# First-tile attention schedule: timing of the softmax sum and normalisation on VectorE, and the window of filler matmuls on TensorE

A Trainium2 kernel in raw Bass, reviewed for correctness before it was run.

## The reference

~~~python
import numpy as np
import jax
import jax.numpy as jnp
def _softmax(x, axis=-1):
    return jax.nn.softmax(x, axis=axis)
def _gelu(x):
    return jax.nn.gelu(x, approximate=True)
def _silu(x):
    return jax.nn.silu(x)
def _sigmoid(x):
    return jax.nn.sigmoid(x)
def _layernorm(x, axis=-1, eps=1e-05):
    m = jnp.mean(x, axis=axis, keepdims=True)
    v = jnp.var(x, axis=axis, keepdims=True)
    return (x - m) / jnp.sqrt(v + eps)
def _scatter_add(tgt, idx, src, axis=0):
    return tgt.at[idx].add(src)
def _segment_sum(src, seg, n):
    return jax.ops.segment_sum(src, seg, n)
kernel_name = 'mk_conv_attn_hybrid_d2_conv_nhwc256_r4_432037'
def setup_inputs(seed: int=0):
    np.random.seed(seed)
    _w = jnp.asarray
    def _rec_inputs():
        import jax
        import jax.numpy as jnp
        _gk = jax.random.key(seed)
        x = -0.0002928 + 1 * jax.random.normal(jax.random.fold_in(_gk, 1), (4, 16, 16, 64), jnp.float32)
        return x
    x = _rec_inputs()
    def _L0_conv_setup():
        import jax, jax.numpy as jnp
        import numpy as np
        from jax import lax
        K_SIZE = 3
        STRIDE = 1
        PADDING = 1
        def _dcnv2(x, offset_w, offset_b, dcn_weight):
            k, stride, padding = (K_SIZE, STRIDE, PADDING)
            N, H, W, C = x.shape
            kk = k * k
            om = lax.conv_general_dilated(x, offset_w, window_strides=(stride, stride), padding='SAME', dimension_numbers=('NHWC', 'HWIO', 'NHWC')) + offset_b
            offset = om[..., :2 * kk]
            mask = jax.nn.sigmoid(om[..., 2 * kk:])
            oH = (H + 2 * padding - (k - 1)) // stride
            oW = (W + 2 * padding - (k - 1)) // stride
            pad_x = jnp.pad(x, ((0, 0), (padding, padding + 1), (padding, padding + 1), (0, 0)))
            base_y = jnp.arange(oH, dtype=x.dtype) * stride + padding
            base_x = jnp.arange(oW, dtype=x.dtype) * stride + padding
            kr = jnp.arange(k, dtype=x.dtype) - (k - 1) / 2.0
            inner_y = jnp.repeat(kr, k)
            inner_x = jnp.tile(kr, k)
            off_yx = offset.reshape(N, oH, oW, kk, 2)
            pos_y = base_y[None, :, None, None] + inner_y[None, None, None, :] + off_yx[..., 0]
            pos_x = base_x[None, None, :, None] + inner_x[None, None, None, :] + off_yx[..., 1]
            pos_y = jnp.clip(pos_y, 0.0, H + 2 * padding - 1.0)
            pos_x = jnp.clip(pos_x, 0.0, W + 2 * padding - 1.0)
            y1 = jnp.floor(pos_y)
            x1 = jnp.floor(pos_x)
            y1i = y1.astype(jnp.int32)
            x1i = x1.astype(jnp.int32)
            y2i = y1i + 1
            x2i = x1i + 1
            gather = jax.vmap(lambda px, yi, xi: px[yi, xi])
            v1 = gather(pad_x, y1i, x1i)
            v2 = gather(pad_x, y1i, x2i)
            v3 = gather(pad_x, y2i, x1i)
            v4 = gather(pad_x, y2i, x2i)
            lh = (pos_y - y1)[..., None]
            lw = (pos_x - x1)[..., None]
            hh = 1.0 - lh
            hw = 1.0 - lw
            value = (hh * hw * v1 + hh * lw * v2 + lh * hw * v3 + lh * lw * v4) * mask[..., None]
            value = jnp.transpose(value, (0, 1, 2, 4, 3)).reshape(N, oH, oW, C * kk)
            w = jnp.transpose(dcn_weight, (1, 2, 3, 0)).reshape(C * kk, -1)
            return jnp.einsum('nhwc,cf->nhwf', value, w)
        key = jax.random.key(seed)
        k1, k2, k3 = jax.random.split(key, 3)
        x = jax.random.normal(k1, (4, 16, 16, 64), dtype=jnp.float32)
        offset_w = jax.random.normal(k2, (3, 3, 64, 27), dtype=jnp.float32) * 0.01
        offset_b = jnp.zeros((1, 1, 1, 27), dtype=jnp.float32)
        dcn_weight = jax.random.normal(k3, (64, 64, 3, 3), dtype=jnp.float32) * 0.02
        return {'x': x, 'offset_w': offset_w, 'offset_b': offset_b, 'dcn_weight': dcn_weight}
    _L0_conv_all = _L0_conv_setup()
    _L0_conv_in = {k: v for k, v in _L0_conv_all.items() if k in ('offset_w', 'offset_b', 'dcn_weight')}
    del _L0_conv_all
    def _L1_attn_setup():
        import jax, jax.numpy as jnp
        import numpy as np
        H = 8
        HD = 32
        LN_EPS = 1e-05
        def _layernorm(x, g, b):
            m = jnp.mean(x, axis=-1, keepdims=True)
            v = jnp.mean(jnp.square(x - m), axis=-1, keepdims=True)
            return (x - m) * jax.lax.rsqrt(v + LN_EPS) * g + b
        key = jax.random.key(seed)
        ks = jax.random.split(key, 8)
        D, DFF = (64, 256)
        B, N = (8, 512)
        s = 0.02
        return {'x': jax.random.normal(ks[0], (B, N, D), jnp.float32), 'w_qkv': jax.random.normal(ks[1], (3 * H * HD, D), jnp.float32) * s, 'w_out': jax.random.normal(ks[2], (D, H * HD), jnp.float32) * s, 'b_out': jnp.zeros((D,), jnp.float32), 'w1': jax.random.normal(ks[3], (DFF, D), jnp.float32) * s, 'wv': jax.random.normal(ks[4], (DFF, D), jnp.float32) * s, 'w2': jax.random.normal(ks[5], (D, DFF), jnp.float32) * s, 'ln1_g': jnp.ones((D,), jnp.float32), 'ln1_b': jnp.zeros((D,), jnp.float32), 'ln2_g': jnp.ones((D,), jnp.float32), 'ln2_b': jnp.zeros((D,), jnp.float32)}
    _L1_attn_all = _L1_attn_setup()
    _L1_attn_in = {k: v for k, v in _L1_attn_all.items() if k in ('w_qkv', 'w_out', 'b_out', 'w1', 'wv', 'w2', 'ln1_g', 'ln1_b', 'ln2_g', 'ln2_b')}
    del _L1_attn_all
    def _L1_ffn_setup():
        import jax, jax.numpy as jnp
        import numpy as np
        from jax import lax
        key = jax.random.key(seed)
        B, T, I, H = (16, 512, 64, 64)
        ks = jax.random.split(key, 13)
        s = 1.0 / np.sqrt(H)
        def w(k, shape):
            return jax.random.uniform(k, shape, jnp.float32, -s, s)
        return {'x': jax.random.normal(ks[0], (B, T, I), jnp.float32), 'U_i': w(ks[1], (I, H)), 'V_i': w(ks[2], (H, H)), 'b_i': w(ks[3], (H,)), 'U_f': w(ks[4], (I, H)), 'V_f': w(ks[5], (H, H)), 'b_f': w(ks[6], (H,)), 'U_c': w(ks[7], (I, H)), 'V_c': w(ks[8], (H, H)), 'b_c': w(ks[9], (H,)), 'U_o': w(ks[10], (I, H)), 'V_o': w(ks[11], (H, H)), 'b_o': w(ks[12], (H,))}
    _L1_ffn_all = _L1_ffn_setup()
    _L1_ffn_in = {k: v for k, v in _L1_ffn_all.items() if k in ('U_i', 'V_i', 'b_i', 'U_f', 'V_f', 'b_f', 'U_c', 'V_c', 'b_c', 'U_o', 'V_o', 'b_o')}
    del _L1_ffn_all
    return {'x': x, 'L0_conv_offset_w': _L0_conv_in['offset_w'], 'L0_conv_offset_b': _L0_conv_in['offset_b'], 'L0_conv_dcn_weight': _L0_conv_in['dcn_weight'], 'L1_attn_w_qkv': _L1_attn_in['w_qkv'], 'L1_attn_w_out': _L1_attn_in['w_out'], 'L1_attn_b_out': _L1_attn_in['b_out'], 'L1_attn_w1': _L1_attn_in['w1'], 'L1_attn_wv': _L1_attn_in['wv'], 'L1_attn_w2': _L1_attn_in['w2'], 'L1_attn_ln1_g': _L1_attn_in['ln1_g'], 'L1_attn_ln1_b': _L1_attn_in['ln1_b'], 'L1_attn_ln2_g': _L1_attn_in['ln2_g'], 'L1_attn_ln2_b': _L1_attn_in['ln2_b'], 'L1_ffn_U_i': _L1_ffn_in['U_i'], 'L1_ffn_V_i': _L1_ffn_in['V_i'], 'L1_ffn_b_i': _L1_ffn_in['b_i'], 'L1_ffn_U_f': _L1_ffn_in['U_f'], 'L1_ffn_V_f': _L1_ffn_in['V_f'], 'L1_ffn_b_f': _L1_ffn_in['b_f'], 'L1_ffn_U_c': _L1_ffn_in['U_c'], 'L1_ffn_V_c': _L1_ffn_in['V_c'], 'L1_ffn_b_c': _L1_ffn_in['b_c'], 'L1_ffn_U_o': _L1_ffn_in['U_o'], 'L1_ffn_V_o': _L1_ffn_in['V_o'], 'L1_ffn_b_o': _L1_ffn_in['b_o']}
def reference(x, L0_conv_offset_w, L0_conv_offset_b, L0_conv_dcn_weight, L1_attn_w_qkv, L1_attn_w_out, L1_attn_b_out, L1_attn_w1, L1_attn_wv, L1_attn_w2, L1_attn_ln1_g, L1_attn_ln1_b, L1_attn_ln2_g, L1_attn_ln2_b, L1_ffn_U_i, L1_ffn_V_i, L1_ffn_b_i, L1_ffn_U_f, L1_ffn_V_f, L1_ffn_b_f, L1_ffn_U_c, L1_ffn_V_c, L1_ffn_b_c, L1_ffn_U_o, L1_ffn_V_o, L1_ffn_b_o):
    import jax
    import jax.numpy as jnp
    def _L0_conv_ref(x, offset_w, offset_b, dcn_weight):
        import jax, jax.numpy as jnp
        import numpy as np
        from jax import lax
        K_SIZE = 3
        STRIDE = 1
        PADDING = 1
        def _dcnv2(x, offset_w, offset_b, dcn_weight):
            k, stride, padding = (K_SIZE, STRIDE, PADDING)
            N, H, W, C = x.shape
            kk = k * k
            om = lax.conv_general_dilated(x, offset_w, window_strides=(stride, stride), padding='SAME', dimension_numbers=('NHWC', 'HWIO', 'NHWC')) + offset_b
            offset = om[..., :2 * kk]
            mask = jax.nn.sigmoid(om[..., 2 * kk:])
            oH = (H + 2 * padding - (k - 1)) // stride
            oW = (W + 2 * padding - (k - 1)) // stride
            pad_x = jnp.pad(x, ((0, 0), (padding, padding + 1), (padding, padding + 1), (0, 0)))
            base_y = jnp.arange(oH, dtype=x.dtype) * stride + padding
            base_x = jnp.arange(oW, dtype=x.dtype) * stride + padding
            kr = jnp.arange(k, dtype=x.dtype) - (k - 1) / 2.0
            inner_y = jnp.repeat(kr, k)
            inner_x = jnp.tile(kr, k)
            off_yx = offset.reshape(N, oH, oW, kk, 2)
            pos_y = base_y[None, :, None, None] + inner_y[None, None, None, :] + off_yx[..., 0]
            pos_x = base_x[None, None, :, None] + inner_x[None, None, None, :] + off_yx[..., 1]
            pos_y = jnp.clip(pos_y, 0.0, H + 2 * padding - 1.0)
            pos_x = jnp.clip(pos_x, 0.0, W + 2 * padding - 1.0)
            y1 = jnp.floor(pos_y)
            x1 = jnp.floor(pos_x)
            y1i = y1.astype(jnp.int32)
            x1i = x1.astype(jnp.int32)
            y2i = y1i + 1
            x2i = x1i + 1
            gather = jax.vmap(lambda px, yi, xi: px[yi, xi])
            v1 = gather(pad_x, y1i, x1i)
            v2 = gather(pad_x, y1i, x2i)
            v3 = gather(pad_x, y2i, x1i)
            v4 = gather(pad_x, y2i, x2i)
            lh = (pos_y - y1)[..., None]
            lw = (pos_x - x1)[..., None]
            hh = 1.0 - lh
            hw = 1.0 - lw
            value = (hh * hw * v1 + hh * lw * v2 + lh * hw * v3 + lh * lw * v4) * mask[..., None]
            value = jnp.transpose(value, (0, 1, 2, 4, 3)).reshape(N, oH, oW, C * kk)
            w = jnp.transpose(dcn_weight, (1, 2, 3, 0)).reshape(C * kk, -1)
            return jnp.einsum('nhwc,cf->nhwf', value, w)
        return _dcnv2(x, offset_w, offset_b, dcn_weight)
    def _L1_attn_ref(x, w_qkv, w_out, b_out, w1, wv, w2, ln1_g, ln1_b, ln2_g, ln2_b):
        import jax, jax.numpy as jnp
        import numpy as np
        H = 8
        HD = 32
        LN_EPS = 1e-05
        def _layernorm(x, g, b):
            m = jnp.mean(x, axis=-1, keepdims=True)
            v = jnp.mean(jnp.square(x - m), axis=-1, keepdims=True)
            return (x - m) * jax.lax.rsqrt(v + LN_EPS) * g + b
        B, N, D = x.shape
        scale = HD ** (-0.5)
        qkv = x @ w_qkv.T
        q, k, v = jnp.split(qkv, 3, axis=-1)
        def to_heads(t):
            return t.reshape(B, N, H, HD).transpose(0, 2, 1, 3)
        q, k, v = (to_heads(q), to_heads(k), to_heads(v))
        sim = jnp.einsum('bhid,bhjd->bhij', q, k) * scale
        attn = jax.nn.softmax(sim, axis=-1)
        o = jnp.einsum('bhij,bhjd->bhid', attn, v)
        o = o.transpose(0, 2, 1, 3).reshape(B, N, H * HD)
        y = o @ w_out.T + b_out
        x1 = _layernorm(y + x, ln1_g, ln1_b)
        ff = jax.nn.gelu(y @ w1.T, approximate=False) * (y @ wv.T)
        ff = ff @ w2.T
        return _layernorm(ff + x1, ln2_g, ln2_b)
    def _L1_ffn_ref(x, U_i, V_i, b_i, U_f, V_f, b_f, U_c, V_c, b_c, U_o, V_o, b_o):
        import jax, jax.numpy as jnp
        import numpy as np
        from jax import lax
        B, T, _ = x.shape
        H = U_i.shape[1]
        xt = jnp.swapaxes(x, 0, 1)
        xi = xt @ U_i + b_i
        xf = xt @ U_f + b_f
        xg = xt @ U_c + b_c
        xo = xt @ U_o + b_o
        h0 = jnp.zeros((B, H), x.dtype)
        c0 = jnp.zeros((B, H), x.dtype)
        def step(carry, xs):
            h, c = carry
            xi_t, xf_t, xg_t, xo_t = xs
            i_t = jax.nn.sigmoid(xi_t + h @ V_i)
            f_t = jax.nn.sigmoid(xf_t + h @ V_f)
            g_t = jnp.tanh(xg_t + h @ V_c)
            o_t = jax.nn.sigmoid(xo_t + h @ V_o)
            c_new = h * c + i_t * g_t
            h_new = o_t * jnp.tanh(c_new)
            return ((h_new, c_new), h_new)
        (_, _), hs = lax.scan(step, (h0, c0), (xi, xf, xg, xo))
        return jnp.swapaxes(hs, 0, 1)
    def _gn(v, G=32, eps=1e-05):
        B_, H_, W_, C_ = v.shape
        g = v.reshape(B_, H_, W_, G, C_ // G)
        m = jnp.mean(g, axis=(1, 2, 4), keepdims=True)
        s = jnp.var(g, axis=(1, 2, 4), keepdims=True)
        return ((g - m) / jnp.sqrt(s + eps)).reshape(v.shape)
    def _ln_c(v, eps=1e-06):
        m = jnp.mean(v, axis=-1, keepdims=True)
        s = jnp.var(v, axis=-1, keepdims=True)
        return (v - m) / jnp.sqrt(s + eps)
    def _ln_t(v, eps=1e-05):
        m = jnp.mean(v, axis=-1, keepdims=True)
        s = jnp.var(v, axis=-1, keepdims=True)
        return (v - m) / jnp.sqrt(s + eps)
    def _to_tokens(v):
        B_, H_, W_, C_ = v.shape
        return v.reshape(B_, H_ * W_, C_)
    def _from_tokens(t, like):
        return t.reshape(like.shape)
    x = x + _L0_conv_ref(_gn(x), L0_conv_offset_w, L0_conv_offset_b, L0_conv_dcn_weight)
    t = _to_tokens(x)
    t = t + _L1_attn_ref(_ln_t(t), L1_attn_w_qkv, L1_attn_w_out, L1_attn_b_out, L1_attn_w1, L1_attn_wv, L1_attn_w2, L1_attn_ln1_g, L1_attn_ln1_b, L1_attn_ln2_g, L1_attn_ln2_b)
    t = t + _L1_ffn_ref(_ln_t(t), L1_ffn_U_i, L1_ffn_V_i, L1_ffn_b_i, L1_ffn_U_f, L1_ffn_V_f, L1_ffn_b_f, L1_ffn_U_c, L1_ffn_V_c, L1_ffn_b_c, L1_ffn_U_o, L1_ffn_V_o, L1_ffn_b_o)
    x = _from_tokens(t, x)
    return x
_drawn_inputs = setup_inputs
def setup_inputs(seed=0):
    import zlib
    import numpy as np
    out = dict(_drawn_inputs(seed))
    spreads = {'L0_conv_offset_b': (0.0, 0.1),
     'L1_attn_b_out': (0.0, 0.1),
     'L1_attn_ln1_g': (1.0, 0.2),
     'L1_attn_ln1_b': (0.0, 0.1),
     'L1_attn_ln2_g': (1.0, 0.2),
     'L1_attn_ln2_b': (0.0, 0.1)}
    factors = {'L1_attn_w_qkv': 8.0,
     'L1_attn_w_out': 8.0,
     'L1_attn_w1': 8.0,
     'L1_attn_wv': 8.0,
     'L1_attn_w2': 8.0,
     'L1_ffn_U_i': 3.742,
     'L1_ffn_V_i': 8.0,
     'L1_ffn_b_i': 8.0,
     'L1_ffn_V_c': 7.553,
     'L1_ffn_b_c': 6.356,
     'L1_ffn_U_o': 3.56,
     'L1_ffn_V_o': 8.0,
     'L1_ffn_b_o': 8.0}
    for name, (base, spread) in spreads.items():
        noise = np.random.default_rng([zlib.crc32(name.encode()), seed]).standard_normal(out[name].shape)
        drawn = base * np.exp(spread * noise) if base else spread * noise
        out[name] = jnp.asarray(drawn.astype(out[name].dtype))
    for name, factor in factors.items():
        out[name] = (out[name] * factor).astype(out[name].dtype)
    return out
~~~

## The kernel before

This version passed the check below.

Parts that the change does not touch are left out, as marked.

~~~python
from contextlib import ExitStack
import numpy as np
import concourse.bass as bass
from concourse import mybir
F32 = mybir.dt.float32
BF16 = mybir.dt.bfloat16
ALU = mybir.AluOpType
ACT = mybir.ActivationFunctionType
AX = mybir.AxisListType
P = 128
B, SIDE, C = 4, 16, 64
N = SIDE * SIDE
TAPS = 9
OFFS = 3 * TAPS
OFFS2 = 2 * OFFS
ZC = TAPS * C // 2
HALVES = N // P
NHEADS, HD = 8, 32
HG = NHEADS * HD // P
HPG = NHEADS // HG
DFF = 256
FT = DFF // P
TT = 32
NT = N // TT
STEPS = TT
HC = C // 2
RING = 2 * STEPS
HATS_AT = 3
BATCH = 3
SLOTS = 2 * BATCH
FIRST = EXP_TABLE = -3
QUERIES = -2
BLOCKS = (-2, -1, 0, 2)
HEADS = (12, 20)
GELU_TABLE = 19
PROJECT = 20
PROJECTED = 21
WIDEN = 22
GELU = 23
NARROW = 25
NARROWED = 26
STATS = (22, 26, 28)
AGGR = (23, 26, 28)
CENTRED = (24, 27)
SCALED = (24, 28, 29)
CELL_INPUT = 30
CELL_READY = 31
LEAD = 32
OUT_LAG = 1
GN_EPS = LN_EPS = 1e-5
COLS_LOAD = 4608
COLS_GROUPS = 4096
COLS_LN = 5632
COLS_TURN = 256
COLS_TURNED = 2048
NS_STEP = 820
NS_FILL = 54
NS_TABLE = 900
MOST = 3 * 512
COLS_EARLY = 512
NS_SCORES, NS_TURN, NS_WEIGH, NS_QUERIES = 535, 274, 290, 480
NS_PROJECT, NS_WIDEN, NS_NARROW, NS_INPUT, NS_PRELOAD, NS_STATES = 430, 545, 420, 140, 600, 210
K_ID, K_PAIR = 0, P
K_BASE = K_PAIR + P
K_GRID = K_BASE + HALVES * TAPS * 2
K_END = K_GRID + SIDE
CW_OW, CW_OB = 0, TAPS * OFFS2
CW_END = CW_OB + 1
AW_QKV, AW_OUT, AW_W1, AW_WV = 0, 768, 768 + HG * C, 768 + HG * C + DFF
AW_W2 = AW_WV + DFF
AW_BO = AW_W2 + FT * C
AW_END = AW_BO + 1
LW_V, LW_U, LW_END = 0, 3 * C, 6 * C
VEC_BO, VEC_G1, VEC_B1, VEC_G2, VEC_B2 = range(5)
def hybrid_kernel(nc, x_fm2, x_fm, conv_w, dcn_w, attn_w, lstm_w, vecs, consts, out):
    ctx = ExitStack()
    with ctx:
        def sb(name, shape, dt=F32):
            return ctx.enter_context(nc.sbuf_tensor(name, shape, dt))
        def bank(name):
            return ctx.enter_context(nc.psum_tensor(name, [P, 512], F32))
        def sem(name):
            return ctx.enter_context(nc.semaphore(name))
        X2 = sb("X2", [P, 2, N])
        X = sb("X", [C, B, N])
        CW = sb("CW", [P, CW_END])
        DW = sb("DW", [P, 2, TAPS * C])
        AW = sb("AW", [P, AW_END])
        LW = sb("LW", [C + 1, LW_END])
        VEC = sb("VEC", [P, 5, C])
        K = sb("K", [P, K_END])
# ... lines 92 to 95 left out
        OW = CW[:, CW_OW:CW_OB].rearrange("p (t o) -> p t o", t=TAPS)
        OB = CW[0:OFFS2, CW_OB:CW_OB + 1]
# ... lines 98 to 103 left out
        XN = sb("XN", [P, 2, SIDE + 2, SIDE + 2])
        XC = sb("XC", [P, 2, N])
        OM = sb("OM", [OFFS2, 2, N])
        POS = sb("POS", [P, 2, B, TAPS, HALVES])
        MK = sb("MK", [P, B, TAPS, HALVES])
        HAT = sb("HAT", [P, 2, B, TAPS, HALVES, SIDE])
        A = sb("A", [P, SLOTS, HALVES, N])
        AT = sb("AT", [P, SLOTS, 2, HALVES, P])
        Z = sb("Z", [P, 2, B, TAPS, C])
# ... lines 113 to 117 left out
        Y = sb("Y", [P, NT, C])
        YB = sb("YB", [P, NT, C])
        TB = sb("TB", [P, NT, C])
        YF = sb("YF", [P, B, N])
        KF = sb("KF", [P, HG, B, N])
        V = sb("V", [P, B, HALVES, NHEADS * HD])
        QB = sb("QB", [P, HG, B, HPG, TT])
        nmax = sb("nmax", [P, 2])
        rinv = sb("rinv", [P, 2])
        E = sb("E", [P, 2, N])
        ET = sb("ET", [P, 2, HALVES, P])
        O = sb("O", [P, HG, TT, B])
        AY = sb("AY", [P, P])
# ... lines 131 to 133 left out
        GE = sb("GE", [P, FT, P])
        FF = sb("FF", [P, FT, P])
# ... lines 136 to 141 left out
        XT = sb("XT", [C + 1, NT, TT, B])
        VW = sb("VW", [P, 3, C])
        UW = sb("UW", [C + 1, 3, C])
        H = sb("H", [P, RING, B])
        SU = sb("SU", [C, B, 3])
        TO = sb("TO", [C, B])
        OUT = sb("OUT", [P, 2, C])
        FB = sb("FB", [P, 512], BF16)
# ... lines 150 to 160 left out
        CS = b_cs[C:P, 0:3 * B].rearrange("p (b q) -> p b q", q=3)
        TC = b_cs[C:P, 3 * B:4 * B]
        GT = b_cs[0:C, 0:3 * B].rearrange("p (b q) -> p b q", q=3)
# ... lines 164 to 189 left out
        GROUPS = [(b, k) for b in range(B) for k in range(TAPS)]
        UNITS = [(hg, b) for hg in range(HG) for b in range(B)]
        NU = len(UNITS)
        LAST = NT * STEPS
# ... lines 194 to 197 left out
        def leaving(g):
            m, o = divmod(g - OUT_LAG, STEPS)
            return m - 1 if o == 0 and 1 <= m <= NT else None
        VALUES_AT = (QUERIES, QUERIES + 1, 0, 1)
        VALUES_OUT_AT = (QUERIES, QUERIES + 1, 2, 3)
        SCORES_AT = [2 * u for u in range(NU)]
        EXP_AT = [2 * u + 1 for u in range(NU)]
        SUM_AT = [2 * u + 2 for u in range(NU)]
        TURN_AT = [2 * u + 3 for u in range(NU)]
        TURNED_AT = [2 * u + 4 for u in range(NU)]
        WEIGH_AT = [2 * u + 5 for u in range(NU)]
        EVERY = range(start(0) + FIRST, LAST + OUT_LAG + 2)
# ... lines 210 to 226 left out
        def _(pool):
# ... lines 228 to 261 left out
            def inverse_root(m, j):
# ... lines 263 to 266 left out
                nc.gpsimd.tensor_tensor(rs[:, j, :], rs[:, j, :], half_neg[:, 0:1], ALU.pow).then_inc(t_rs, 1)
            def normalised(m, u):
                i = NU * m + u
                pool.wait_ge(e_inv, i + 1)
                nc.gpsimd.tensor_scalar(E[:, i % 2, :], E[:, i % 2, :], rinv[:, i % 2:i % 2 + 1], 1.0, ALU.mult, ALU.mult
                                        ).then_inc(e_norm, 1)
            for g in EVERY:
                for m, o in at(g):
                    if m > 0 and o in SUM_AT:
                        normalised(m, SUM_AT.index(o))
                    if o in AGGR:
                        inverse_root(m, AGGR.index(o))
        @block.tensor
        def _(pe):
# ... lines 281 to 320 left out
            def turn(g):
# ... lines 322 to 324 left out
                if 2 <= g < SLOTS:
                    pe.wait_ge(z_sb, 4 * B)
                elif g >= SLOTS:
                    pe.wait_ge(at_sb, g - SLOTS + 1)
                for pt in range(2):
# ... lines 330 to 378 left out
            def queries(m):
                if m >= 1:
                    pe.wait_ge(et_sb, NU * m)
                else:
                    pe.wait_ge(k_sb, 3)
                for hg in range(HG):
# ... lines 385 to 387 left out
            def scores(m, u):
# ... lines 389 to 392 left out
                if i >= 2:
                    pe.wait_ge(e_inv, i - 1)
                else:
                    pe.wait_ge(k_sb, 4)
                nc.tensor.matmul(b_s[i % 2][:, 0:N], QB[:, hg, b, :, :].rearrange("p h t -> p (h t)"), KF[:, hg, b, :],
                                 start=True, stop=True).then_inc(s_mm, 1)
            def turn_probs(m, u):
                i = NU * m + u
                if u == 0:
                    pe.wait_ge(q_done, NU * (m + 1))
                elif i >= 1:
                    pe.wait_ge(et_sb, i)
                pe.wait_ge(e_norm, i + 1)
# ... lines 406 to 434 left out
                                          O[:, hg, :, :].rearrange("p t b -> p (t b)"), start=(hg == 0), stop=(hg == HG - 1))
                mm.then_inc(yf_mm, 1)
            def project(m):
                for hg in range(HG):
                    mm = nc.tensor.matmul(b_pv[:, 0:C], O[:, hg, :, :].rearrange("p t b -> p (t b)"),
                                          AW[:, AW_OUT + C * hg:AW_OUT + C * (hg + 1)], start=(hg == 0), stop=(hg == HG - 1))
                mm.then_inc(y_mm, 1)
            def widen(m, part):
                dst = (b_t, b_pv)[part]
                if part == 0:
                    pe.wait_ge(ay_done, m + 1)
                else:
                    pe.wait_ge(r_done, 2 * m + 1)
                for j in range(FT):
                    w = AW_W1 + P * (FT * part + j)
                    mm = nc.tensor.matmul(dst[:, P * j:P * (j + 1)], AW[:, w:w + P], AY[:], start=True, stop=True)
                mm.then_inc(h_mm, 1)
            def narrow(m):
                pe.wait_ge(ff_done, m + 1)
                for j in range(FT):
                    mm = nc.tensor.matmul(b_t[:, 0:C], FF[:, j, :], AW[:, AW_W2 + C * j:AW_W2 + C * (j + 1)],
                                          start=(j == 0), stop=(j == FT - 1))
                mm.then_inc(ff_mm, 1)
            def turn_input(m):
                pe.wait_ge(ln3_done, m + 1)
                nc.tensor.transpose(b_t[0:C, 0:P], LN3[:], ident).then_inc(xt_mm, 1)
            def turn_states(m):
                pe.wait_ge(h_done, STEPS * (m + 1))
                pe.wait_ge(xt_done, min(m + 2, NT))
                r = slice(STEPS * (m % 2), STEPS * (m % 2) + STEPS)
                nc.tensor.transpose(b_t[:, 0:C], H[0:C, r, :].rearrange("p s b -> p (s b)"), ident[0:C, 0:C]
                                    ).then_inc(out_mm, 1)
            def preload(m):
                pe.wait_ge(xt_done, m + 1)
                if m >= 2:
                    pe.wait_ge(gates, STEPS * (m - 1))
                    pe.wait_ge(o_gate, STEPS * (m - 1))
                else:
                    pe.wait_ge(v_sb, B)
                    pe.wait_ge(lw_done, 6)
                    pe.wait_ge(zeroed, 9)
                for gate in range(3):
                    nc.tensor.matmul(gate_out(m, gate, slice(0, C), slice(0, P)), UW[:, gate, :],
                                     XT[:, m, :, :].rearrange("p s b -> p (s b)"), start=(gate != 1), stop=True,
                                     skip_group_check=True)
            def switched(g):
                return any(o in (EXP_TABLE + 1, GELU_TABLE + 1) for _, o in at(g))
            def planned(g):
                ns = 0
                for m, o in at(g):
                    ns += NS_QUERIES * (o == QUERIES) + NS_SCORES * (o in SCORES_AT) + NS_WEIGH * (o in WEIGH_AT)
                    ns += NS_TURN * (o in TURN_AT) + NS_PROJECT * (o in (PROJECT, PROJECTED))
                    ns += NS_WIDEN * (o in (WIDEN, WIDEN + 1)) + NS_NARROW * (o == NARROW)
                    ns += NS_INPUT * (o == CELL_INPUT) + NS_PRELOAD * (o == CELL_READY)
                return ns + NS_STATES * (leaving(g) is not None) - NS_TABLE * switched(g)
            def beside(g):
                for m, o in at(g):
                    if o == CELL_INPUT:
                        turn_input(m)
                    if o == CELL_READY:
                        preload(m)
                    if o == QUERIES:
                        queries(m)
                    if m == 0 and o in VALUES_AT:
                        values(VALUES_AT.index(o))
                    ahead = 2 if m == 0 else 0
                    if o + ahead in SCORES_AT:
                        scores(m, SCORES_AT.index(o + ahead))
                    if o in WEIGH_AT:
                        weigh(m, WEIGH_AT.index(o))
                    if o in TURN_AT:
                        turn_probs(m, TURN_AT.index(o))
                    if o == PROJECT:
                        project_turned(m)
                    if o == PROJECTED:
                        project(m)
                    if o == WIDEN:
                        widen(m, 0)
                    if o == WIDEN + 1:
                        widen(m, 1)
                    if o == NARROW:
                        narrow(m)
                if leaving(g) is not None:
                    turn_states(leaving(g))
            def gate_sums(m, s, gate):
                for r in (slice(0, HC), slice(HC, C)):
                    mm = nc.tensor.matmul(gate_out(m, gate, r, slice(B * s, B * (s + 1))), VW[:, gate, r],
                                          H[:, (STEPS * m + s - 1) % RING, :], start=False, stop=True,
                                          skip_group_check=True)
                return mm
            for g in EVERY:
                if 0 <= g < LAST:
                    m, s = divmod(g, STEPS)
                    if g >= 1:
                        pe.wait_ge(h_done, g)
                    gate_sums(m, s, 0)
                    gate_sums(m, s, 1).then_inc(ig_mm, 1)
                    idle = b_cell[(m + 1) % 2]
                    cols = P * ((NS_STEP - planned(g)) // NS_FILL)
                    if not switched(g):
                        cols = min(cols, MOST)
                    if g == LAST - 1:
                        cols = 0
                    gate_sums(m, s, 2).then_inc(o_mm, 1)
                    fill(cols, idle)
                elif start(0) + WEIGH_AT[0] < g < start(0) + CELL_READY:
                    fill(COLS_EARLY if g < start(0) + NARROWED else MOST, b_cell[1])
                beside(g)
        @block.scalar
        def _(act):
            act.dma_start(K[:], consts).then_inc(ld_k, 16)
            act.dma_start(X[:], x_fm).then_inc(ld_x1, 16)
            act.dma_start(LW[:], lstm_w).then_inc(ld_lw, 16)
            nc.scalar.preload_act_table(ACT.Exp)
            act.wait_ge(gn_rs, 1)
            act.wait_ge(xn_done, 2)
            for j in range(2):
                nc.scalar.copy(XC[:, j, :].rearrange("p (y x) -> p y x", y=SIDE), XN[:, j, 1:SIDE + 1, 1:SIDE + 1]
                               ).then_inc(xc_done, 1)
            def z_out(i):
                b, pt = divmod(i, 2)
                for m in range(2):
                    act.wait_ge(z_mm, 2 * i + m + 1)
                    nc.scalar.copy(Z[:, pt, b, :, :].rearrange("p k f -> p (k f)")[:, ZC * m:ZC * (m + 1)],
                                   b_z[2 * (i % 3) + m][:, 0:ZC]).then_inc(z_sb, 1)
            act.wait_ge(om_mm, 1)
            for j in range(2):
                nc.scalar.activation(OM[:, j, :], b_om[0:OFFS2, N * j:N * (j + 1)], ACT.Identity, bias=OB
                                     ).then_inc(om_low, 1)
            z_out(0)
            act.wait_ge(omt_done, 1)
            for i in range(4):
                j, h = divmod(i, 2)
                src = b_omt[:, OFFS2 * i:OFFS2 * (i + 1)].rearrange("p (b o) -> p b o", b=2)[:, :, 18:27]
                nc.scalar.activation(MK[:, 2 * j:2 * j + 2, :, h], src, ACT.Tanh, scale=0.5).then_inc(mask_act, 1)
            def hats_abs(b):
                v = HAT[:, :, b, :, :, :].rearrange("p d k h v -> p d (k h v)")
                act.wait_ge(dist, b + 1)
                nc.scalar.activation(v, v, ACT.Abs).then_inc(hat_abs, 1)
            def hats_relu(b):
                v = HAT[:, :, b, :, :, :].rearrange("p d k h v -> p d (k h v)")
                act.wait_ge(hat_abs, b + 1)
                nc.scalar.activation(v, v, ACT.Relu, bias=1.0, scale=-1.0).then_inc(hat_act, 1)
            z_out(1)
            z_out(2)
            hats_abs(0)
            hats_relu(0)
            for i in range(3, 2 * B):
                z_out(i)
            for g, (b, k) in enumerate(GROUPS):
                if k == HATS_AT and b + 1 < B:
                    hats_abs(b + 1)
                if k == HATS_AT + 2 and b + 1 < B:
                    hats_relu(b + 1)
                act.wait_ge(at_mm, g + 1)
                if g >= SLOTS:
                    act.wait_ge(cv_mm, g - SLOTS + 1)
                nc.scalar.copy(AT[:, g % SLOTS, :, :, :].rearrange("p a h q -> p (a h q)"), b_at[g % SLOTS][:]
                               ).then_inc(at_sb, 1)
            act.wait_ge(zeroed, 9)
            act.wait_ge(t0_mm, 2)
            nc.scalar.copy(T0[:, 4:8, :].rearrange("p n c -> p (n c)"), b_t0[1][:, 0:4 * C]).then_inc(t0_sb, 1)
            act.wait_ge(ln0_st, 1)
            nc.scalar.copy(T0[:, 0:4, :].rearrange("p n c -> p (n c)"), b_t0[0][:, 0:4 * C]).then_inc(t0_sb, 1)
            for i in range(2):
                act.wait_ge(yt_mm, i + 1)
                nc.scalar.copy(YF[0:C, :, P * i:P * (i + 1)].rearrange("p b q -> p q b"),
                               banks[1 + i][0:C, :].rearrange("p (q b) -> p q b", b=B)).then_inc(yf_done, 1)
            for i in range(4):
                hg, m = divmod(i, 2)
                act.wait_ge(k_mm, i + 1)
                nc.scalar.copy(KF[:, hg, 2 * m:2 * m + 2, :].rearrange("p b q -> p (b q)"), banks[3 + i][:]
                               ).then_inc(k_sb, 1)
            def blocks(m, part):
                act.wait_ge(q_mm, m + 1)
                if m >= 1:
                    act.wait_ge(s_mm, NU * m)
                hg = part // 2
                for h in range(2 * (part % 2), 2 * (part % 2) + 2):
                    r = slice(HD * h, HD * (h + 1))
                    nc.scalar.mul(QB[r, hg, :, h, :], b_et[r, P * hg:P * (hg + 1)].rearrange("p (b t) -> p b t", b=B),
                                  HD ** -0.5).then_inc(q_done, 1)
            def exponents(m, u):
                i = NU * m + u
                act.wait_ge(s_max, i + 1)
                if i >= 2:
                    act.wait_ge(et_mm, i - 1)
                nc.scalar.activation(E[:, i % 2, :], b_s[i % 2][:, 0:N], ACT.Exp, bias=nmax[:, i % 2:i % 2 + 1],
                                     accum_out=rsum[i % 2]).then_inc(e_done, 1)
            def turned(m, u):
                i = NU * m + u
                act.wait_ge(et_mm, i + 1)
                if i >= 2:
                    act.wait_ge(pv_mm, i - 1)
                nc.scalar.copy(ET[:, i % 2, :, :].rearrange("p h q -> p (h q)"), b_et[:, 0:N]).then_inc(et_sb, 1)
            def gelu(m):
                act.wait_ge(h_mm, 2 * m + 1)
                nc.scalar.activation(GE[:].rearrange("p j q -> p (j q)"), b_t[:, 0:FT * P], ACT.Gelu).then_inc(ge_done, 1)
            act.wait_ge(zeroed, 9)
            for g in EVERY:
                if 0 <= g < LAST:
                    m, s = divmod(g, STEPS)
                    act.wait_ge(ig_mm, g + 1)
                    nc.scalar.activation(GT[:, :, 1:3].rearrange("p b g -> p g b"),
                                         b_cell[m % 2][0:C, 0:2 * P].rearrange("p (g s b) -> p g s b", g=2, b=B)[:, :, s, :],
                                         ACT.Tanh).then_inc(gates, 1)
                    act.wait_ge(o_mm, g + 1)
                    nc.scalar.activation(TO[:], gate_out(m, 2, slice(0, C), slice(B * s, B * (s + 1))), ACT.Tanh
                                         ).then_inc(o_gate, 1)
                    act.wait_ge(cell, g + 1)
                    nc.scalar.activation(TC, CS[:, :, 2], ACT.Tanh, scale=0.5).then_inc(tanh_c, 1)
                for m, o in at(g):
                    if m > 0 and o == EXP_TABLE:
                        nc.scalar.preload_act_table(ACT.Exp)
                    if o in BLOCKS:
                        blocks(m, BLOCKS.index(o))
                    if m == 0 and o in VALUES_OUT_AT[2:]:
                        b = VALUES_OUT_AT.index(o)
                        act.wait_ge(v_mm, b + 1)
                        nc.scalar.copy(V[:, b, :, :].rearrange("p h d -> p (h d)"), b_v[b][:]).then_inc(v_sb, 1)
                    if o in EXP_AT:
                        exponents(m, EXP_AT.index(o))
                    if o in TURNED_AT:
                        turned(m, TURNED_AT.index(o))
                    if o == GELU_TABLE:
                        nc.scalar.preload_act_table(ACT.Gelu)
# ... lines 661 to 663 left out
        def _(dve):
# ... lines 665 to 744 left out
            for i in range(2):
                if i == 0:
                    dve.wait_ge(t0_mm, 1)
                else:
                    dve.wait_ge(t0_sb, 1)
                for n in range(4 * i, 4 * i + 4):
                    tokens = b_t0[0][:, C * n:C * (n + 1)] if i == 0 else T0[:, n, :]
                    ins = nc.vector.bn_stats(st0[:, n, :], tokens)
                ins.then_inc(ln0_st, 1)
# ... lines 754 to 757 left out
            for n in range(NT):
                if n % 4 == 0:
                    dve.wait_ge(ln0_rs, n // 4 + 1)
                nc.vector.tensor_scalar(Y[:, n, :], T0[:, n, :], mv0[:, n, 0:1], rs0[:, n, :], ALU.subtract,
                                        ALU.mult).then_inc(y_done, 1)
            dve.wait_ge(yb_done, 2)
            def values_out(b):
                dve.wait_ge(v_mm, b + 1)
                nc.vector.tensor_copy(V[:, b, :, :].rearrange("p h d -> p (h d)"), b_v[b][:]).then_inc(v_sb, 1)
            def largest(m, u):
                i = NU * m + u
                dve.wait_ge(s_mm, i + 1)
                nc.vector.tensor_reduce(nmax[:, i % 2:i % 2 + 1], b_s[i % 2][:, 0:N], AX.X, ALU.max, negate=True
                                        ).then_inc(s_max, 1)
            def inverse_sum(m, u):
                i = NU * m + u
                dve.wait_ge(e_done, i + 1)
                if i >= 2:
                    dve.wait_ge(e_norm, i - 1)
                nc.vector.reciprocal(rinv[:, i % 2:i % 2 + 1], rsum[i % 2]).then_inc(e_inv, 1)
            def normalised(m, u):
                i = NU * m + u
                dve.wait_ge(e_inv, i + 1)
                nc.vector.tensor_scalar(E[:, i % 2, :], E[:, i % 2, :], rinv[:, i % 2:i % 2 + 1], None, ALU.mult
                                        ).then_inc(e_norm, 1)
            def heads_out(m, hg):
                dve.wait_ge(pv_mm, NU * m + B * (hg + 1))
                if m >= 1:
                    dve.wait_ge(y_mm, m)
                nc.vector.tensor_copy(O[:, hg, :, :].rearrange("p t b -> p b t"),
                                      b_pv[:, P * hg:P * (hg + 1)].rearrange("p (b t) -> p b t", b=B)).then_inc(o_done, 1)
            def norm_stats(m, j, src):
                nc.vector.bn_stats(st[:, j, :], src).then_inc(st_done, 1)
            def norm_aggr(m, j):
                dve.wait_ge(st_done, 3 * m + j + 1)
                nc.vector.bn_aggr(mv[:, j, :], st[:, j, :]).then_inc(t_mv, 1)
            def norm_apply(m, j, dst, src):
                dve.wait_ge(t_rs, 3 * m + j + 1)
                return nc.vector.tensor_scalar(dst, src, mv[:, j, 0:1], rs[:, j, :], ALU.subtract, ALU.mult)
            def centre(m, j, r, gain):
                dve.wait_ge(t_mv, 3 * m + j + 1)
                nc.vector.scalar_tensor_tensor(out=r, in0=r, scalar=mv[:, j, 0:1], in1=VEC[:, gain, :],
                                               op0=ALU.subtract, op1=ALU.mult).then_inc(centred, 1)
            def scale(m, j, dst, r, bias):
                dve.wait_ge(centred, 2 * m + j + 1)
                dve.wait_ge(t_rs, 3 * m + j + 1)
                return nc.vector.scalar_tensor_tensor(out=dst, in0=r, scalar=rs[:, j, :], in1=bias,
                                                      op0=ALU.mult, op1=ALU.add)
            def beside_gates(g):
                for m, o in at(g):
                    if m == 0 and o in VALUES_OUT_AT[:2]:
                        values_out(VALUES_OUT_AT.index(o))
                    if m == 0 and o == VALUES_OUT_AT[-1] + 3:
                        dve.wait_ge(v_sb, B)
                        nc.vector.memset(CS, 0.0).then_inc(cs_zero, 1)
                        nc.vector.memset(GT[:, :, 0], 0.0).then_inc(cs_zero, 1)
                    if o in EXP_AT:
                        largest(m, EXP_AT.index(o))
                    if o in HEADS:
                        heads_out(m, HEADS.index(o))
                    if o == PROJECTED:
                        dve.wait_ge(yf_mm, m + 1)
                        nc.vector.tensor_scalar(AY[0:C, :], b_t[0:C, 0:P], AW[0:C, AW_BO:AW_BO + 1], None, ALU.add
                                                ).then_inc(ay_done, 1)
                    if o == WIDEN:
                        dve.wait_ge(y_mm, m + 1)
                        nc.vector.tensor_tensor(R1[:], b_pv[:, 0:C], YB[:, m, :], ALU.add).then_inc(r_done, 1)
                    if o == AGGR[0]:
                        norm_aggr(m, 0)
                    if o == CENTRED[0]:
                        centre(m, 0, R1[:], VEC_G1)
                    if o == SCALED[0]:
                        scale(m, 0, X1[:], R1[:], VEC[:, VEC_B1, :]).then_inc(x1_done, 1)
                    if o == NARROW:
                        dve.wait_ge(ge_done, m + 1)
                        dve.wait_ge(h_mm, 2 * m + 2)
                        nc.vector.tensor_tensor(FF[:].rearrange("p j q -> p (j q)"), b_pv[:, 0:FT * P],
                                                GE[:].rearrange("p j q -> p (j q)"), ALU.mult).then_inc(ff_done, 1)
                    if o == NARROWED:
                        dve.wait_ge(ff_mm, m + 1)
                        dve.wait_ge(x1_done, m + 1)
                        nc.vector.tensor_tensor(R2[:], b_t[:, 0:C], X1[:], ALU.add).then_inc(r_done, 1)
                    if o == STATS[1]:
                        dve.wait_ge(r_done, 2 * m + 2)
                        norm_stats(m, 1, R2[:])
                    if o == CENTRED[1]:
                        centre(m, 1, R2[:], VEC_G2)
                    if o == SCALED[1]:
                        scale(m, 1, T1[:, m, :], R2[:], TB[:, m, :]).then_inc(t1_done, 1)
                    if o == STATS[2]:
                        dve.wait_ge(t1_done, m + 1)
                        norm_stats(m, 2, T1[:, m, :])
                    if o == CELL_READY:
                        dve.wait_ge(xt_mm, m + 1)
                        nc.vector.tensor_copy(XT[0:C, m, :, :].rearrange("p t b -> p (t b)"), b_t[0:C, 0:P]
                                              ).then_inc(xt_done, 1)
                if leaving(g - 1) is not None:
                    m = leaving(g - 1)
                    dve.wait_ge(out_mm, m + 1)
                    if m >= 2:
                        dve.wait_ge(stored, 16 * (m - 1))
                    nc.vector.scalar_tensor_tensor(out=OUT[:, m % 2, :], in0=b_t[:, 0:C], scalar=0.5, in1=T1[:, m, :],
                                                   op0=ALU.mult, op1=ALU.add).then_inc(out_add, 1)
            def beside_tanh(g):
                for m, o in at(g):
                    if o in SUM_AT:
                        inverse_sum(m, SUM_AT.index(o))
                        if m == 0:
                            normalised(m, SUM_AT.index(o))
                    if o == STATS[0]:
                        dve.wait_ge(r_done, 2 * m + 1)
                        norm_stats(m, 0, R1[:])
                    if o == AGGR[1]:
                        norm_aggr(m, 1)
                    if o == AGGR[2]:
                        norm_aggr(m, 2)
                    if o == SCALED[2]:
                        norm_apply(m, 2, LN3[:], T1[:, m, :]).then_inc(ln3_done, 1)
            for g in EVERY:
                cell_step = 0 <= g < LAST
                if cell_step:
                    if g >= 1:
                        dve.wait_ge(h_done, g)
                    else:
                        dve.wait_ge(cs_zero, 2)
                    nc.vector.scalar_tensor_tensor(out=SU[:, :, 2], in0=H[0:C, (g - 1) % RING, :], scalar=0.5,
                                                   in1=CS[:, :, 2], op0=ALU.mult, op1=ALU.mult).then_inc(u_done, 1)
                beside_gates(g)
                if cell_step:
                    dve.wait_ge(gates, g + 1)
                    dve.wait_ge(u_done, g + 1)
                    nc.vector.tensor_tensor_scan(CS.rearrange("p b q -> p (b q)"),
                                                 GT.rearrange("p b q -> p (b q)"),
                                                 SU[:].rearrange("p b q -> p (b q)"), 0.0,
                                                 op0=ALU.mult, op1=ALU.add).then_inc(cell, 1)
                beside_tanh(g)
                if cell_step:
                    dve.wait_ge(tanh_c, g + 1)
                    dve.wait_ge(o_gate, g + 1)
                    if g % STEPS == 0 and g >= RING:
                        dve.wait_ge(out_mm, g // STEPS - 1)
                    nc.vector.scalar_tensor_tensor(out=H[0:C, g % RING, :], in0=TO[:], scalar=1.0, in1=TC,
                                                   op0=ALU.add, op1=ALU.mult).then_inc(h_done, 1)
def shape_constants():
    k = np.zeros((P, K_END), np.float32)
    p = np.arange(P)
    k[p, K_ID + p] = 1.0
    k[:, K_PAIR:K_PAIR + P] = np.where(p[:, None] // 2 == p[None, :] // 2, 0.5, 0.0)
    base = np.zeros((P, HALVES, TAPS, 2), np.float32)
    for h in range(HALVES):
        for t in range(TAPS):
            base[:, h, t, 0] = (P * h + p) // SIDE + 1 + t // 3 - 1
            base[:, h, t, 1] = p % SIDE + 1 + t % 3 - 1
    k[:, K_BASE:K_GRID] = base.reshape(P, 36)
    k[:, K_GRID:K_GRID + SIDE] = np.arange(1, SIDE + 1)
    return k
def packed(i):
    f = {n: np.asarray(a) for n, a in i.items()}
    x = f["x"].reshape(B // 2, 2, N, C)
    a = {}
    a["x_fm2"] = np.ascontiguousarray(x.transpose(1, 3, 0, 2).reshape(P, 2, N))
    a["x_fm"] = np.ascontiguousarray(f["x"].reshape(B, N, C).transpose(2, 0, 1))
    cw = np.zeros((P, CW_END), np.float32)
    ow = f["L0_conv_offset_w"].reshape(TAPS, C, OFFS).transpose(1, 0, 2)
    dcn = np.zeros((P, 2, TAPS * C), np.float32)
    dw = f["L0_conv_dcn_weight"].transpose(1, 2, 3, 0).reshape(C, TAPS * C)
    for h in range(2):
        r = slice(C * h, C * (h + 1))
        cw[r, 0:CW_OB].reshape(C, TAPS, 2, OFFS)[:, :, h, :] = ow
        dcn[r, h] = dw
        cw[OFFS * h:OFFS * (h + 1), CW_OB] = f["L0_conv_offset_b"].reshape(OFFS)
    a["conv_w"] = cw
    a["dcn_w"] = dcn
    aw = np.zeros((P, AW_END), np.float32)
    aw[0:C, AW_QKV:AW_OUT] = f["L1_attn_w_qkv"].T
    aw[:, AW_OUT:AW_W1] = f["L1_attn_w_out"].T.reshape(HG, P, C).transpose(1, 0, 2).reshape(P, HG * C)
    aw[0:C, AW_W1:AW_WV] = f["L1_attn_w1"].T
    aw[0:C, AW_WV:AW_W2] = f["L1_attn_wv"].T
    aw[:, AW_W2:AW_BO] = f["L1_attn_w2"].T.reshape(FT, P, C).transpose(1, 0, 2).reshape(P, FT * C)
    aw[0:C, AW_BO] = f["L1_attn_b_out"]
    a["attn_w"] = aw
    lw = np.zeros((C + 1, LW_END), np.float32)
    for j, g in enumerate("ico"):
        lw[0:C, LW_V + C * j:LW_V + C * (j + 1)] = f[f"L1_ffn_V_{g}"]
        lw[0:C, LW_U + C * j:LW_U + C * (j + 1)] = f[f"L1_ffn_U_{g}"]
        lw[C, LW_U + C * j:LW_U + C * (j + 1)] = f[f"L1_ffn_b_{g}"]
    a["lstm_w"] = lw
    a["vecs"] = np.stack([f[f"L1_attn_{n}"] for n in ("b_out", "ln1_g", "ln1_b", "ln2_g", "ln2_b")])
    a["consts"] = shape_constants()
    return a
def kernel(**inputs):
    import concourse.bacc as _bacc
    from concourse.bass_utils import run_bass_kernel_spmd as _run
    nc = _bacc.Bacc("TRN2", target_bir_lowering=False, num_devices=1)
    arrays = packed(inputs)
    args = [nc.dram_tensor(f"in_{n}", a.shape, F32, kind="ExternalInput").ap() for n, a in arrays.items()]
    out = nc.dram_tensor("out_0_dram", (NT, P, C), F32, kind="ExternalOutput").ap()
    hybrid_kernel(nc, *args, out)
    r = _run(nc, [{f"in_{n}": a for n, a in arrays.items()}], core_ids=[0])
    tiles = r.results[0]["out_0_dram"].reshape(NT, TT, B, C)
    return tiles.transpose(2, 0, 1, 3).reshape(B, SIDE, SIDE, C)
~~~

## The change

In the first token tile there is no recurrent cell to run beside attention, so the attention pipeline alone sets the pace. The change moves that tile's reciprocal of the row sum and the normalisation two slots later in the VectorE order, so that the row maximum of the next unit is issued before the engine waits for the exponentials of the current one. Scores already run two slots ahead for this tile, and the later sums are meant to match that lead. The filler matmuls that keep TensorE busy now begin only after the last weighting, so they no longer stand between the attention matmuls.

~~~diff
--- before.py
+++ after.py
@@ -536,9 +536,9 @@
                     if g == LAST - 1:
                         cols = 0
                     gate_sums(m, s, 2).then_inc(o_mm, 1)
                     fill(cols, idle)
-                elif start(0) + WEIGH_AT[0] < g < start(0) + CELL_READY:
+                elif start(0) + WEIGH_AT[-1] < g < start(0) + CELL_READY:
                     fill(COLS_EARLY if g < start(0) + NARROWED else MOST, b_cell[1])
                 beside(g)
         @block.scalar
         def _(act):
@@ -859,12 +859,13 @@
                     nc.vector.scalar_tensor_tensor(out=OUT[:, m % 2, :], in0=b_t[:, 0:C], scalar=0.5, in1=T1[:, m, :],
                                                    op0=ALU.mult, op1=ALU.add).then_inc(out_add, 1)
             def beside_tanh(g):
                 for m, o in at(g):
-                    if o in SUM_AT:
-                        inverse_sum(m, SUM_AT.index(o))
+                    behind = 2 if m == 0 else 0
+                    if o - behind in SUM_AT:
+                        inverse_sum(m, SUM_AT.index(o - behind))
                         if m == 0:
-                            normalised(m, SUM_AT.index(o))
+                            normalised(m, SUM_AT.index(o - behind))
                     if o == STATS[0]:
                         dve.wait_ge(r_done, 2 * m + 1)
                         norm_stats(m, 0, R1[:])
                     if o == AGGR[1]:
~~~

## The check

The check is the build for the chip, then a run in the instruction-level simulator with its race detector on. The run must end, and the outputs must be finite and agree with the reference within bounds. The ways it can end:

A. it passes
B. a data race: two accesses to the same memory (SBUF, PSUM or DRAM) that nothing orders, a PSUM bank conflict among them
C. a semaphore race: a wait that different increments can meet, or an increment or clear that is not ordered with a wait and can change what the wait sees
D. deadlock or hang: instructions wait on each other for ever, whether the build finds the cycle, the simulator stops, or the run times out
E. NaN or inf turns up in an output or on the way
F. wrong values: finite, but they differ from the reference by more than the check allows
G. a read of memory that was never written or still holds another tile's data, or an access out of bounds
H. the build refuses the kernel: no space, an operand or instruction that the hardware rules do not allow, or a check of the builder such as low-precision accumulation
I. the chip stops the program with an error

## The review, before the run

The kernel synchronises by hand with semaphores, and each engine runs its slots in program order. A slot shift on VectorE is safe only if no other engine's wait closes a loop through it. Slots below are `o` for `m == 0`; NU = 8.

**Positions after the change, unit u**
- TensorE: `scores` at 2u-2 (`ahead = 2`), `turn_probs` at 2u+3, `weigh` at 2u+5.
- ScalarE: `exponents` at 2u+1, `turned` at 2u+4.
- VectorE: `largest` at 2u+1 in `beside_gates`. `inverse_sum` and `normalised` move from 2u+2 to 2u+4 in `beside_tanh`. `heads_out` stays at `HEADS = (12, 20)` in `beside_gates`, which comes before `beside_tanh` of the same slot.

**Buffers (safe)**
- `b_s[i % 2]`: `scores(u)` waits `e_inv >= i - 1`. That follows `inverse_sum(u-2)`, which waited for `e_done`, so both readers have finished.
- `nmax` and `rsum`: the chain `e_inv`, `s_mm`, `s_max` protects reuse even though `largest(u+1)` now precedes `inverse_sum(u)`.
- `E`: `exponents` waits `et_mm >= i - 1`. `rinv`: `inverse_sum` waits `e_norm >= i - 1`.
- `e_norm` takes 8 increments from VectorE in tile 0 and GpSimd's afterwards. The handover still runs through `e_inv`, and unit 7 ends at slot 18, before tile 1 begins its sums.

**Fill window (safe)**
It now covers slots 20 to 30 instead of 6 to 30. It only removes TensorE writes to `b_cell[1]`, and the remaining ones come later in the same program order. `preload` opens its own groups, so it does not depend on the fills.

**Waits in steady state**
- `scores(u)` at slot 2u-2 needs `inverse_sum(u-2)` at VectorE slot 2u. VectorE must first pass `largest(u-1)` at 2u-1, whose scores were issued at 2u-4. This is fine alone.
- `turn_probs(u)` at 2u+3 needs `normalised(u)` at VectorE 2u+4. VectorE passes `largest(u+1)` first, whose scores were issued at 2u. This is fine alone.
- `exponents(u)` needs `turn_probs(u-2)`, at TensorE 2u-1. This is fine.
- `memset(CS)` at slot 6 waits `v_sb >= B`; the ScalarE copies are at slots 2 and 3. This is fine.

**`heads_out` (least trusted)**
- VectorE slot 12, in `beside_gates`: `heads_out(0, 0)` runs `dve.wait_ge(pv_mm, NU * m + B * (hg + 1))`, that is `pv_mm >= 4`. One increment per unit is implied by `act.wait_ge(pv_mm, i - 1)` in `turned`. The fourth is `weigh(3)`, at `WEIGH_AT[3] = 11` on TensorE.
- TensorE reaches slot 10 first. There `o + ahead = 12`, so it issues `scores(0, 6)`, which waits `e_inv >= 5`. The fifth increment is `inverse_sum(4)`.
- `SUM_AT[4] = 10`, and with `behind = 2` VectorE issues `inverse_sum(4)` at slot 12 in `beside_tanh`, after `heads_out(0, 0)`.

The loop is closed. TensorE stands at slot 10 with `e_inv` = 4 (units 0 to 3, from slots 4, 6, 8 and 10) and needs 5. VectorE stands at slot 12 with `pv_mm` = 3 (weighs at slots 5, 7 and 9) and needs 4. ScalarE can finish `exponents(5)` at slot 11, then blocks in `turned(4)`, because `turn_probs(4)` lies in TensorE slot 11. GpSimd does not normalise for `m == 0`, and nothing else can raise either semaphore.

In the version before, `inverse_sum(4)` ran at VectorE slot 10, ahead of `heads_out` at 12, so the wait at `scores(0, 6)` was met.

The second `heads_out`, at slot 20, would be fine: `normalised(7)` is at slot 18 and `weigh(7)` at TensorE 19. Only the first position of `HEADS` is caught.

**Numerics, shapes and dtypes**
The arithmetic is unchanged and no operand changes.

Chances: A 3%, B 1%, C 1%, D 93%, E 0.5%, F 0.5%, G 0.5%, H 0.3%, I 0.2%.

Forecast: D

## The result

The version deadlocked.

~~~text
DeadlockException: Deadlock detected!
simulate(): machine quiescent with 22 timeline(s) still parked — deadlock:
  core 0 I-117: parked on SemWait { wait: SyncWait { sync_type: semaphore, id: 166, ant_name: Some("t_mv"), wait_mode: sem_ge_imm, wait_value: Some(1), wait_reg: None }, receive_overhead_ns: 35 }
  core 0 I-119: parked on DeviceAcquire { device: Engine { engine: Pool, component: WAIT_STAGE }, role: OTHER, parts: DeviceParts { mask: 65535, mode: 0 } }
  core 0 I-121: parked on DeviceAcquire { device: Engine { engine: Pool, component: WAIT_STAGE }, role: OTHER, parts: DeviceParts { mask: 65535, mode: 0 } }
  core 0 I-123: parked on DeviceAcquire { device: Engine { engine: Pool, component: WAIT_STAGE }, role: OTHER, parts: DeviceParts { mask: 65535, mode: 0 } }
  core 0 I-125: parked on DeviceAcquire { device: Engine { engine: Pool, component: WAIT_STAGE }, role: OTHER, parts: DeviceParts { mask: 65535, mode: 0 } }
  core 0 I-127: parked on DeviceAcquire { device: Engine { engine: Pool, component: WAIT_STAGE }, role: OTHER, parts: DeviceParts { mask: 65535, mode: 0 } }
  core 0 I-129: parked on DeviceAcquire { device: Engine { engine: Pool, component: WAIT_STAGE }, role: OTHER, parts: DeviceParts { mask: 65535, mode: 0 } }
  core 0 I-131: parked on DeviceAcquire { device: Engine { engine: Pool, component: WAIT_STAGE }, role: OTHER, parts: DeviceParts { mask: 65535, mode: 0 } }
  core 0 I-133: parked on DeviceAcquire { device: Engine { engine: Pool, component: WAIT_STAGE }, role: OTHER, parts: DeviceParts { mask: 65535, mode: 0 } }
  core 0 I-141: parked on DeviceAcquire { device: Engine { engine: Pool, component: ISSUE_QUEUE }, role: OTHER, parts: DeviceParts { mask: 65535, mode: 0 } }
  core 0 I-4653: parked on SemWait { wait: SyncWait { sync_type: semaphore, id: 154, ant_name: Some("et_mm"), wait_mode: sem_ge_imm, wait_value: Some(5), wait_reg: None }, receive_overhead_ns: 4 }
  core 0 I-58: parked on SemWait { wait: SyncWait { sync_type: semaphore, id: 186, ant_name: Some("out_add"), wait_mode: sem_ge_imm, wait_value: Some(1), wait_reg: None }, receive_overhead_ns: 0 }
  core 0 I-6897: parked on SemWait { wait: SyncWait { sync_type: semaphore, id: 156, ant_name: Some("pv_mm"), wait_mode: sem_ge_imm, wait_value: Some(4), wait_reg: None }, receive_overhead_ns: 7 }
  core 0 I-6899: parked on DeviceAcquire { device: Engine { engine: DVE, component: WAIT_STAGE }, role: OTHER, parts: DeviceParts { mask: 65535, mode: 0 } }
  core 0 I-840: parked on DeviceAcquire { device: Engine {
~~~

## The repair

A later version passed the same check. Against the failing version:

~~~diff
--- before.py
+++ after.py
@@ -26,18 +26,19 @@
 HC = C // 2
 RING = 2 * STEPS
 HATS_AT = 3
 BATCH = 3
 SLOTS = 2 * BATCH
 FIRST = EXP_TABLE = -3
 QUERIES = -2
 BLOCKS = (-2, -1, 0, 2)
 HEADS = (12, 20)
+HEADS_FIRST = (14, 20)
 GELU_TABLE = 19
 PROJECT = 20
 PROJECTED = 21
 WIDEN = 22
 GELU = 23
 NARROW = 25
 NARROWED = 26
 STATS = (22, 26, 28)
 AGGR = (23, 26, 28)
@@ -807,20 +808,21 @@
                 for m, o in at(g):
                     if m == 0 and o in VALUES_OUT_AT[:2]:
                         values_out(VALUES_OUT_AT.index(o))
                     if m == 0 and o == VALUES_OUT_AT[-1] + 3:
                         dve.wait_ge(v_sb, B)
                         nc.vector.memset(CS, 0.0).then_inc(cs_zero, 1)
                         nc.vector.memset(GT[:, :, 0], 0.0).then_inc(cs_zero, 1)
                     if o in EXP_AT:
                         largest(m, EXP_AT.index(o))
-                    if o in HEADS:
-                        heads_out(m, HEADS.index(o))
+                    heads = HEADS_FIRST if m == 0 else HEADS
+                    if o in heads:
+                        heads_out(m, heads.index(o))
                     if o == PROJECTED:
                         dve.wait_ge(yf_mm, m + 1)
                         nc.vector.tensor_scalar(AY[0:C, :], b_t[0:C, 0:P], AW[0:C, AW_BO:AW_BO + 1], None, ALU.add
                                                 ).then_inc(ay_done, 1)
                     if o == WIDEN:
                         dve.wait_ge(y_mm, m + 1)
                         nc.vector.tensor_tensor(R1[:], b_pv[:, 0:C], YB[:, m, :], ALU.add).then_inc(r_done, 1)
                     if o == AGGR[0]:
                         norm_aggr(m, 0)
~~~

## Which parts matter

Each of these was run through the same check:

- only the part of the repair at lines 35 to 35 (from `GELU_TABLE = 19`) of the failing version: deadlocked, as before

## Why

The fault is the two-slot delay of the first tile's row-sum work, while the first collection of heads stayed where it was. The changed lines are `behind = 2 if m == 0 else 0` and `if o - behind in SUM_AT:` in `beside_tanh`. The line they clash with is unchanged: `HEADS = (12, 20)`.

Take tile 0, where NU = 8 and a unit's index i equals u.

**VectorE in code order.** Slot 10, in `beside_tanh`, holds `inverse_sum(0, 3)`. Slot 11 holds `largest(0, 5)`. Slot 12 calls `beside_gates` first, and so `heads_out(0, 0)`. Only then does `beside_tanh` of slot 12 hold `inverse_sum(0, 4)`, because `SUM_AT[4]` is 10 and `behind` adds 2.

**TensorE in code order.** Slot 9 holds `weigh(0, 2)` and `turn_probs(0, 3)`. Slot 10 holds `scores(0, 6)`, because `ahead = 2`. Slot 11 holds `weigh(0, 3)`, then `turn_probs(0, 4)`.

**The cycle.** `heads_out(0, 0)` runs `dve.wait_ge(pv_mm, NU * m + B * (hg + 1))`, which asks for 4. The three weighings at TensorE slots 5, 7 and 9 give 3, and the fourth comes at slot 11, behind `scores(0, 6)`. That call runs `pe.wait_ge(e_inv, i - 1)` with i = 6 and asks for 5. VectorE has given 4, and the fifth is `inverse_sum(0, 4)`, behind `heads_out(0, 0)`. Neither engine can move.

**The tool's lines.** The wait on `pv_mm` for 4 fits `heads_out(0, 0)`, and an instruction parked at VectorE's wait stage fits one queued behind it. `turned(0, 5)` on ScalarE also asks `pv_mm` for 4, but ScalarE cannot have reached it. ScalarE passes `exponents(0, 5)` at slot 11 and stops at slot 12 in `turned(0, 4)`, which asks `et_mm` for 5; `turn_probs(0, 4)` lies past TensorE's block. That is the printed wait on `et_mm`. The waits on `t_mv` and `out_add` are for later VectorE work and are consequences.

In the version before, `inverse_sum(0, 4)` stood at VectorE slot 10, ahead of the heads at slot 12, so the fifth `e_inv` arrived in time.

**The repair.** `HEADS_FIRST = (14, 20)` with `heads = HEADS_FIRST if m == 0 else HEADS` moves `heads_out(0, 0)` to slot 14, after `inverse_sum(0, 4)` at slot 12. TensorE then passes slot 10 and reaches `weigh(0, 3)` at slot 11. Its next such wait, `scores(0, 7)` at slot 12, needs `inverse_sum(0, 5)`, which is now behind the heads in VectorE slot 14. The heads, though, need only `weigh(0, 3)` at slot 11, before that wait. Along these waits the order is acyclic, and this version passed, so this is a cure. No wait was dropped or lowered.

The new constant alone deadlocked as before, since nothing reads it until the selection line does. The selection without the constant was not run and would name an undefined value. The two belong together.

The second position, 20, is the same in both tuples. The narrower fill window had no part: the passing version keeps it, and it only removes TensorE work.

**Not settled.** The printed message is cut off before TensorE's wait on `e_inv` appears, so that half of the cycle rests on the code. Slot 13 for the first heads also looks free of this cycle by the same order (not run).

## On a chip

It would hang on a chip too: by the code each engine would wait on a semaphore that only the other's later instruction can raise. The Trainium skill's "Debugging Trainium Hangs" names an unsatisfiable set of semaphore waits as a kernel-level cause of hangs, and describes how a stuck execute ends in a timeout; no run on a chip is shown.

## The review in hindsight

The review was right, and the deciding step was to place all VectorE work of a slot in order, not only the moved calls. Each shifted wait taken alone was marked fine: "This is fine alone." It then took the unmoved `heads_out` at slot 12, saw that `beside_gates` precedes `beside_tanh`, and put numbers on both sides: `e_inv` at 4 where 5 is needed, `pv_mm` at 3 where 4 is needed.

Its prediction that ScalarE "blocks in `turned(4)`" matches the printed wait on `et_mm` for 5, and its `pv_mm` value matches the printed 4. Its remark that "Only the first position of `HEADS` is caught" agrees with the repair, which moved 12 to 14 and kept 20.

One small weakness does not touch the result. That `weigh` raises `pv_mm` once per unit was inferred from another wait, because its body is among the lines left out; the review called it implied.

## What to carry to other kernels

When work on one in-order engine is moved later in a hand-synchronised schedule, list every other wait on that engine that it now falls behind, including those in code the change leaves alone. For each, count the value it needs, find the instruction that supplies it, and check whether the supplier's engine must first pass a wait that depends, directly or through another engine, on the moved work. Checking each moved call against its own waiters is not enough: here each of those waits was fine taken alone, and the cycle ran through another call at a fixed slot.
